# A change to a kernel

A Trainium2 kernel in raw Bass. Each change is traced through the code before it is run; then its result is given, and at the end why.

## The inputs

The reference program's inputs, by name, type and shape:

~~~text
L0_attn_x: float32 [8, 512, 128]
L0_attn_wq_w: float32 [128, 128]
L0_attn_wq_b: float32 [128]
L0_attn_wk_w: float32 [128, 128]
L0_attn_wk_b: float32 [128]
L0_attn_wv_w: float32 [128, 128]
L0_attn_wv_b: float32 [128]
L0_ffn_w1_w: float32 [512, 128]
L0_ffn_w1_s: float32 [512]
L0_ffn_w2_w: float32 [512, 128]
L0_ffn_w2_s: float32 [512]
L0_ffn_h1_w: float32 [512, 512]
L0_ffn_h1_s: float32 [512]
L0_ffn_h2_w: float32 [512, 512]
L0_ffn_h2_s: float32 [512]
L0_ffn_w3_w: float32 [128, 512]
L0_ffn_w3_s: float32 [128]
L1_attn_Wq: float32 [128, 128]
L1_attn_Wk: float32 [128, 128]
L1_attn_Wv: float32 [128, 128]
L1_attn_Wo: float32 [128, 128]
L1_ffn_w_gate: float32 [352, 128]
L1_ffn_w_up: float32 [352, 128]
L1_ffn_w_down: float32 [128, 352]
L2_attn_norm_w: float32 [128]
L2_attn_Wq: float32 [128, 128]
L2_attn_bq: float32 [128]
L2_attn_Wk: float32 [128, 128]
L2_attn_bk: float32 [128]
L2_attn_Wv: float32 [128, 128]
L2_attn_bv: float32 [128]
L2_attn_Wo: float32 [128, 128]
L2_attn_bo: float32 [128]
L2_ffn_wqkv: float32 [2, 128, 1536]
L2_ffn_q_scale: float32 [2, 64]
L2_ffn_k_scale: float32 [2, 64]
L2_ffn_wo: float32 [2, 512, 128]
L2_ffn_ln_g: float32 [2, 128]
L2_ffn_ln_b: float32 [2, 128]
L2_ffn_w1: float32 [2, 128, 682]
L2_ffn_b1: float32 [2, 682]
L2_ffn_w2: float32 [2, 341, 128]
L2_ffn_b2: float32 [2, 128]
L3_attn_Wk: float32 [32, 128]
L3_attn_Wv: float32 [32, 128]
L3_attn_Wq: float32 [32, 128]
L3_attn_Wo: float32 [128, 32]
L3_attn_ckw: float32 [32, 4]
L3_attn_ckb: float32 [32]
L3_attn_cvw: float32 [32, 4]
L3_attn_cvb: float32 [32]
L3_attn_cqw: float32 [32, 4]
L3_attn_cqb: float32 [32]
L3_attn_mW1: float32 [32, 32]
L3_attn_mW2: float32 [32, 32]
L3_attn_aW: float32 [32, 128]
L3_attn_ab: float32 [32]
L3_attn_eW: float32 [32, 128]
L3_attn_eb: float32 [32]
L3_attn_tW: float32 [32, 128]
L3_attn_tb: float32 [32]
L3_attn_norm_g: float32 [128]
L3_attn_gW: float32 [128, 128]
L3_attn_gb: float32 [128]
L3_ffn_w12: float32 [8, 512, 128]
L3_ffn_w3: float32 [8, 128, 256]
L3_ffn_gate_w: float32 [8, 128]
~~~

## The kernel

This version passes the check below. Parts that the changes do not touch are left out, as marked.

~~~python
from contextlib import ExitStack
import numpy as np
import concourse.bass as bass
from concourse import mybir
F32 = mybir.dt.float32
BF16 = mybir.dt.bfloat16
U32 = mybir.dt.uint32
ALU = mybir.AluOpType
ACT = mybir.ActivationFunctionType
AX = mybir.AxisListType
P = 128
BATCH, T, D = 8, 512, 128
NT = T // P
H, HD = 16, 8
NG = H // 4
EPS_LN = 1e-5
NEG = -1.0e30
HID0 = 512
I1, BLK = 352, 16
INNER, LH, LD, WIN, HID2 = 512, 8, 64, 64, 341
DM, CH = 32, 64
# ... lines 22 to 28 stand in the diff
    def tick(self, ins):
        self.n += 1
        ins.then_inc(self.sem, 1)
    def wait(self):
        if self.n:
            self.eng.wait_ge(self.sem, self.n)
    def do(self, ins):
        self.tick(ins)
        self.wait()
class Kit:
    def __init__(self, nc, ctx):
        self.nc = nc
        self.pool = [ctx.enter_context(nc.semaphore(f"sig{i}")) for i in range(POOL)]
        self.saved = ctx.enter_context(nc.semaphore("parts_saved"))
        self.spread = [ctx.enter_context(nc.semaphore(f"quad_spread{g}")) for g in range(NG)]
        self.factor_stored = ctx.enter_context(nc.semaphore("factor_stored"))
        self.late_landed = ctx.enter_context(nc.semaphore("late_landed"))
        first = self.pool[0].num
        assert [s.num for s in self.pool + [self.saved] + self.spread + [self.factor_stored]] == list(
            range(first, first + POOL + NG + 2))
    def clear(self, spread=False):
        first = self.pool[0].num
        self.nc.vector.sem_clear(range(first, first + (POOL + NG + 2 if spread else POOL)))
        self.nc.all_engine_barrier()
NAMED = {}
def sbuf(nc, ctx, name, shape, dt=F32):
    NAMED[name] = NAMED.get(name, 0) + 1
    if NAMED[name] > 1:
        name = f"{name}_{NAMED[name]}"
    return ctx.enter_context(nc.sbuf_tensor(name, shape, dt))
def keep_busy(nc, K, bank, n):
    for _ in range(n):
        nc.tensor.matmul(K.ps[:, bank, :], K.identb[:, :], K.filler[:, :], start=True, stop=True)
def fp4_blocks(nc, ch, V, Q, a, acc, sc, rs, npart, n):
    nb = n // BLK
    v = V.rearrange("p (b k) -> p b k", k=BLK)
    q = Q.rearrange("p (b k) -> p b k", k=BLK)
    A = a[0:npart, 0:n]
    C = acc[0:npart, 0:n]
    s, r = sc[0:npart, 0:nb], rs[0:npart, 0:nb]
    ch.do(nc.vector.tensor_reduce(s, v, AX.X, ALU.max, apply_absolute_value=True))
    yield
    ch.do(nc.vector.tensor_scalar(s, s, 1.0 / 6.0, 1e-12, ALU.mult, ALU.max))
    yield
    ch.do(nc.vector.reciprocal(r, s))
    yield
    ch.do(nc.vector.tensor_tensor(A.rearrange("p (b k) -> p b k", k=BLK), v,
                                  r.unsqueeze(2).to_broadcast([npart, nb, BLK]), ALU.mult))
    yield
    ch.do(nc.vector.scalar_tensor_tensor(A, A, -1.0, A, ALU.mult, ALU.max))
    yield
    ch.do(nc.vector.tensor_scalar(C, A, 5.0, 2.0, ALU.is_gt, ALU.mult))
    yield
    ch.do(nc.vector.scalar_tensor_tensor(C, A, 3.5, C, ALU.is_gt, ALU.add))
    yield
    ch.do(nc.vector.scalar_tensor_tensor(C, A, 2.5, C, ALU.is_gt, ALU.add))
    yield
    ch.do(nc.vector.tensor_scalar(C, C, 2.0, None, ALU.mult))
    yield
    for mid in (1.75, 1.25, 0.75, 0.25):
        ch.do(nc.vector.scalar_tensor_tensor(C, A, mid, C, ALU.is_gt, ALU.add))
        yield
    ch.do(nc.vector.tensor_scalar(A, V, 0.0, 2.0, ALU.is_ge, ALU.mult))
    yield
    ch.do(nc.vector.scalar_tensor_tensor(A, A, 1.0, C, ALU.subtract, ALU.mult))
    yield
    ch.do(nc.vector.tensor_scalar(s, s, 0.5, None, ALU.mult))
    yield
    ch.do(nc.vector.tensor_tensor(q, A.rearrange("p (b k) -> p b k", k=BLK),
                                  s.unsqueeze(2).to_broadcast([npart, nb, BLK]), ALU.mult))
    yield
def quantize_weights(nc, K, w, q, scr, ch, quantized):
    values = w[:, :, :].rearrange("p c d -> p (c d)")
    for _ in fp4_blocks(nc, ch, values, q[:, :, :].rearrange("p c d -> p (c d)"), *scr, P, 9 * D):
        pass
    nc.vector.engine_nop().then_inc(quantized, 1)
def weight_turns(K, q):
    turns = []
    for m in range(2):
        for c in range(3):
# ... lines 109 to 119 left out
def gated_layer_norm(nc, K):
    silu_done, vec, var_ready, rstd_ready, xn_ready, turned, evac = K.pool[0:7]
    with nc.Block() as block:
# ... lines 123 to 146 left out
        def _(pe):
            keep_busy(nc, K, 3, 18)
# ... lines 149 to 151 left out
            keep_busy(nc, K, 3, 3)
# ... lines 153 to 158 left out
def prepare(nc, K, layer, beside=None, then=None):
# ... lines 160 to 166 left out
    with ExitStack() as tmp:
# ... lines 168 to 172 left out
        with nc.Block() as block:
# ... lines 174 to 269 left out
            def _(pe):
                keep_busy(nc, K, 3, 13)
# ... lines 272 to 274 left out
                if rms:
                    keep_busy(nc, K, 3, 9)
# ... lines 277 to 295 left out
                else:
# ... lines 297 to 303 left out
                    if not rms:
                        keep_busy(nc, K, 3, 34)
# ... lines 306 to 371 left out
def attention(nc, K, causal, wo=None, bo=None, combine=True, beside=None, after_store=False):
    (scored, reduced, turned, hi_ready, lo_ready, masked, rows, scored2, exped, weighed, oT_ready, oturned, vec,
# ... lines 374 to 398 left out
        _, maxima, second, _, _ = at_step(s)
        uses += [("maxima", g) for g in maxima] + [("second", m) for m in second]
    place = {use: i for i, use in enumerate(uses)}
    def bank(*use):
        return 2 + place[use] % 3
    with ExitStack() as tmp:
# ... lines 405 to 409 left out
        with nc.Block() as block:
            @block.tensor
            def _(pe):
# ... lines 413 to 434 left out
                def second_scores(m):
                    g, (k, j) = m // 16, divmod(m % 16, 4)
                    h, b = 4 * g + j, bank("second", m)
# ... lines 438 to 444 left out
                for s in range(STEPS):
                    first, maxima, second, weigh, back = at_step(s)
                    for g in maxima:
                        pe.wait_ge(reduced, PER * (g + 1))
                        bank_read("maxima", g)
                        for t in range(NT):
                            mm = nc.tensor.transpose(K.ps[0:4, bank("maxima", g), t * P:(t + 1) * P],
# ... lines 452 to 459 left out
                    for n, m in zip((first + [None, None])[0:2], (second + [None, None])[0:2]):
                        if n is not None:
                            first_scores(n)
                            if causal and s < LAG:
                                keep_busy(nc, K, 3, 1)
                        if m is not None:
                            second_scores(m)
                            if causal and s > 8 * NG + 1:
                                keep_busy(nc, K, 0, 1)
                    for q in weigh:
# ... lines 470 to 481 left out
                        mm.then_inc(weighed, 1)
# ... lines 483 to 494 left out
                keep_busy(nc, K, 3, 8 if causal else 12)
            @block.scalar
            def _(act):
                for s in range(-beside.BEFORE, STEPS):
                    _, maxima, second, weigh, _ = at_step(s)
                    for g in maxima:
# ... lines 501 to 503 left out
                        nc.scalar.activation(mparts[:, g % 2, 0, :], K.ps[0:4, bank("maxima", g), :],
                                             ACT.Identity).then_inc(hi_ready, 1)
                    for m in second:
                        k = m % 16 // 4
                        q = m // 4
                        if q >= QUADS:
                            act.wait_ge(weighed, q - QUADS + 1)
                        act.wait_ge(scored2, m + 1)
                        q0 = k * P if causal else 0
                        nc.scalar.activation(probs[:, 4 * (q % QUADS) + m % 4, q0:T], K.ps[:, bank("second", m), q0:T],
                                             ACT.Exp, scale=scale).then_inc(exped, 1)
                    for q in weigh:
                        g, k = divmod(q, NT)
                        if k == NT - 1:
                            act.wait_ge(weighed, q + 1)
# ... lines 519 to 550 left out
            def _(dve):
                ch = Chain(dve, vec)
                def lower_parts(maxima):
                    for g in maxima:
                        dve.wait_ge(hi_ready, g + 1)
                        nc.vector.tensor_tensor(mparts[:, g % 2, 1, :], K.ps[0:4, bank("maxima", g), :],
# ... lines 557 to 599 left out
        K.clear(spread=True)
# ... lines 601 to 603 left out
        self.nc, self.K = nc, K
# ... lines 605 to 614 left out
        nc, K = self.nc, self.K
# ... lines 616 to 645 left out
        nc, K = self.nc, self.K
# ... lines 647 to 664 left out
        nc, K = self.nc, self.K
# ... lines 666 to 682 left out
        self.nc, self.K = nc, K
# ... lines 684 to 691 left out
        nc, K = self.nc, self.K
# ... lines 693 to 728 left out
        nc, K = self.nc, self.K
# ... lines 730 to 746 left out
        nc, K = self.nc, self.K
# ... lines 748 to 750 left out
        for _ in fp4_blocks(nc, ch, K.xn[:, :, :].rearrange("p t d -> p (t d)"),
                            self.xq[:, :, :].rearrange("p t d -> p (t d)"), *self.scr, P, NT * D):
# ... lines 753 to 764 left out
        for _ in fp4_blocks(nc, ch, flat, flat, *self.scr, P, NT * I1):
# ... lines 766 to 768 left out
def copy_shifted(nc, K, turned, shifted, bank):
    def scalar(act):
        act.wait_ge(turned, 1)
        nc.scalar.activation(K.shT[0:64, :], K.ps[0:64, bank, :], ACT.Identity).then_inc(shifted, 1)
    def vector(dve):
        nc.vector.memset(K.shT[64:128, 0:1], 0.0)
        dve.wait_ge(turned, 1)
        nc.vector.tensor_copy(K.shT[64:128, 1:T], K.ps[64:128, bank, 0:T - 1]).then_inc(shifted, 1)
    return scalar, vector
def local_qkv(nc, K, ctx, L):
# ... lines 779 to 790 left out
    def tensor(pe, banks_free=None):
# ... lines 792 to 795 left out
        if banks_free:
            keep_busy(nc, K, 3, 12)
            banks_free()
        pe.wait_ge(shifted, 2)
        def project(t):
            if t >= 2:
                if t == 2:
                    keep_busy(nc, K, 6, 8)
# ... lines 804 to 820 left out
        for t in range(NT):
            if t + 2 < NT:
                project(t + 2)
            if t:
                pe.wait_ge(v_copied, 3)
                keep_busy(nc, K, 2, 8)
# ... lines 827 to 898 left out
def local_attention(nc, K, L):
    (scored, lowered, exped, zeroed, summed, inverted, scaled, turned, copied, kept, weighed, oT_ready,
# ... lines 901 to 903 left out
    with ExitStack() as tmp:
# ... lines 905 to 909 left out
        with nc.Block() as block:
            @block.tensor
            def _(pe):
# ... lines 913 to 946 left out
                def weigh(p):
# ... lines 948 to 959 left out
                    mm.then_inc(weighed, 1)
# ... lines 961 to 980 left out
            def _(dve):
# ... lines 982 to 995 left out
                def copy(w):
# ... lines 997 to 999 left out
                    if p >= 2 and u == 0:
                        dve.wait_ge(weighed, p - 1)
# ... lines 1002 to 1016 left out
            def _(act):
# ... lines 1018 to 1028 left out
                def copy(w):
# ... lines 1030 to 1032 left out
                    if p >= 2 and u == 0:
                        act.wait_ge(weighed, p - 1)
                    nc.scalar.activation(pT[:, p % 2, 1, first * P:(first + n) * P], K.ps[:, 5, 0:n * P],
                                         ACT.Identity).then_inc(kept, 1)
                def output(p):
                    act.wait_ge(weighed, p + 1)
# ... lines 1039 to 1058 left out
class Glu(Beside):
# ... lines 1060 to 1062 left out
        self.nc, self.K, self.L = nc, K, L
# ... lines 1064 to 1073 left out
    def tensor(self, pe):
        nc, K, L = self.nc, self.K, self.L
# ... lines 1076 to 1085 left out
        keep_busy(nc, K, 3, 12)
# ... lines 1087 to 1113 left out
        nc, K, L = self.nc, self.K, self.L
# ... lines 1115 to 1144 left out
        nc, K = self.nc, self.K
# ... lines 1146 to 1150 left out
        nc, K, L = self.nc, self.K, self.L
# ... lines 1152 to 1165 left out
    K.v_tm = sbuf(nc, ctx, "v_tm", [P, NT, INNER])
    K.qT = sbuf(nc, ctx, "qT", [P, LH // 2, T])
    K.kT = sbuf(nc, ctx, "kT", [P, LH // 2, T])
    K.oT = sbuf(nc, ctx, "oT2", [P, LH // 2, T])
# ... lines 1170 to 1189 left out
def experts(nc, K, b, next_x):
# ... lines 1191 to 1194 left out
    with ExitStack() as tmp:
# ... lines 1196 to 1211 left out
        with nc.Block() as block:
            @block.tensor
            def _(pe):
# ... lines 1215 to 1249 left out
                keep_busy(nc, K, 0, 14)
# ... lines 1251 to 1402 left out
        K = Kit(nc, ctx)
        K.ps = ctx.enter_context(nc.psum_tensor("banks", [P, 8, 512], F32))
        K.x_d = nc.dram_tensor("x_scratch", [BATCH, T, D], F32, kind="Internal").ap()
        K.fac_d = nc.dram_tensor("factor_scratch", [BATCH, T, D], F32, kind="Internal").ap()
        K.parts_d = nc.dram_tensor("parts_scratch", [2, 3, H * HD, T], BF16, kind="Internal").ap()
        K.ones_d = nc.dram_tensor("ones_scratch", [2, H, T], BF16, kind="Internal").ap()
        K.kvq_d = nc.dram_tensor("kvq_scratch", [BATCH, 96, T], F32, kind="Internal").ap()
        K.aet_d = nc.dram_tensor("aet_scratch", [BATCH, 96, T], F32, kind="Internal").ap()
        def sb(name, shape, dt=F32, c=ctx):
            return sbuf(nc, c, name, shape, dt)
        K.ident = sb("ident", [P, P])
        K.neghalf = sb("neghalf", [P, 2 * NT * LH])
        K.stats = sb("stats", [P, NT, 6])
        K.mv = sb("mv", [P, NT, 2])
        K.var = sb("var", [P, NT])
        K.rstd = sb("rstd", [P, NT])
# ... lines 1419 to 1422 left out
def batch_loop(nc, K, ctx, A, out):
    def sb(name, shape, dt=F32):
        return sbuf(nc, ctx, name, shape, dt)
# ... lines 1426 to 1436 left out
    K.w0_qkv = whole("w0_qkv", loads=soon)
    K.b0_qkv = whole("b0_qkv", bc=True, loads=soon)
    K.w0_1, K.w0_2, K.w0_h1, K.w0_h2, K.w0_3 = [
        whole(n, loads=soon) for n in ("w0_1", "w0_2", "w0_h1", "w0_h2", "w0_3")]
    K.s0_1, K.s0_2, K.s0_h1, K.s0_h2 = [whole(n, loads=soon) for n in ("s0_1", "s0_2", "s0_h1", "s0_h2")]
    K.s0_3 = whole("s0_3", bc=True, loads=soon)
    K.w1_q, K.w1_k, K.w1_v, K.w1_o = [whole(n) for n in ("w1_q", "w1_k", "w1_v", "w1_o")]
    K.w_gu = sb("w_gu", [P, 2 * I1])
    K.w_down = sb("w_down", [P, 3, D])
    K.w2_q, K.w2_k, K.w2_v, K.w2_ao = [whole(n) for n in ("w2_q", "w2_k", "w2_v", "w2_ao")]
    K.b2_q, K.b2_k = whole("b2_q"), whole("b2_k")
    K.b2_v, K.b2_ao, K.rmsw = [whole(n, bc=True) for n in ("b2_v", "b2_ao", "rmsw")]
    K.w2_qkv, K.w2_o, K.w2_up, K.w2_down, K.b2_up, K.b2_down, K.ln2_g, K.ln2_b = [], [], [], [], [], [], [], []
# ... lines 1450 to 1462 left out
    K.w3_up, K.w3_down, K.w3_gate, K.w3_kvq, K.w3_aet, K.w3_g = [
        whole(n) for n in ("w3_up", "w3_down", "w3_gate", "w3_kvq", "w3_aet", "w3_g")]
    K.g3_b, K.norm3 = whole("g3_b", bc=True), whole("norm3", bc=True)
    K.conv_w, K.conv_b, K.b3_aet = whole("conv_w"), whole("conv_b"), whole("b3_aet")
    cos, sin = rope_tables()
    K.rope_cos = whole("rope_cos", nc.inline_tensor(cos, name="rope_cos_c").ap(), loads=soon)
    K.rope_sin = whole("rope_sin", nc.inline_tensor(sin, name="rope_sin_c").ap(), loads=soon)
    K.iota8 = whole("iota8", nc.inline_tensor(np.arange(E3, dtype=np.float32), name="iota8_c").ap(), bc=True)
    K.cosq, K.sinq, K.cosk, K.sink = [[sb(f"{n}{L}", [P, NT, LD]) for L in range(2)]
                                      for n in ("cosq", "sinq", "cosk", "sink")]
    K.x, K.xn, K.att, K.g = [sb(n, [P, NT, D]) for n in ("x", "xn", "att", "g")]
    K.v32 = sb("v32", [P, NT, H, 32])
    K.xnT = sb("xnT", [P, T])
    K.identb = sb("identb", [P, P], BF16)
    K.filler = sb("filler", [P, T], BF16)
    K.mask_q = sb("mask_q", [P, P], BF16)
    K.mask_k = sb("mask_k", [P, P], BF16)
    K.mask_bands = sb("mask_bands", [P, 3, P + WIN], BF16)
    soon.insert(0, (K.x[:, :, :], x_tiles(0)))
    with ExitStack() as tmp:
# ... lines 1483 to 1498 left out
        K.late_loads = len(late)
        turns = weight_turns(K, q4)
        first_landed, soon_landed, filled, vec, pvec, quantized, turned, copied = K.pool[0:8]
        with nc.Block() as block:
# ... lines 1503 to 1517 left out
            def _(pool):
                ch = Chain(pool, pvec)
                nc.gpsimd.memset(ones[:, :, :], 1.0).then_inc(filled, 1)
                nc.gpsimd.memset(K.filler[:, :], 1.0)
# ... lines 1522 to 1538 left out
                        nc.vector.tensor_tensor(t[:, :, :], tabs[:, m, :, :],
                                                qks[:, L, m, :].unsqueeze(1).to_broadcast([P, NT, LD]), ALU.mult)
                dve.wait_ge(turned, len(turns))
                for _, _, ps, dst in turns:
                    nc.vector.tensor_copy(dst, ps).then_inc(copied, 1)
            @block.tensor
            def _(pe):
                pe.wait_ge(quantized, 1)
                for src, n, ps, _ in turns:
                    nc.tensor.transpose(ps, src, K.ident[0:n, 0:n]).then_inc(turned, 1)
        K.clear()
    with nc.Fori(0, BATCH) as b:
        def rows():
            c = ExitStack()
            K.qs = sbuf(nc, c, "qs", [P, H, T], BF16)
            K.ks = sbuf(nc, c, "ks", [P, H, T], BF16)
            return c
        with rows():
            with ExitStack() as prep:
                K.parts = sbuf(nc, prep, "parts", [P, 2, 3, T], BF16)
                ffn = TernaryFfn(nc, K, prep).start(nc)
                prepare(nc, K, 0, beside=ffn)
                attention(nc, K, False, beside=ffn, after_store=True)
        with rows():
            with ExitStack() as prep:
                K.parts = sbuf(nc, prep, "parts", [P, 2, 3, T], BF16)
                ffn = Fp4Ffn(nc, K, prep).start(nc)
                prepare(nc, K, 1, beside=ffn)
                attention(nc, K, True, K.w1_o, beside=ffn)
        with ExitStack() as two:
            K.xr, K.y = [sbuf(nc, two, n, [P, NT, D]) for n in ("xr", "y")]
            K.shT = sbuf(nc, two, "shT", [P, T])
            with ExitStack() as prep:
                K.xrT = sbuf(nc, prep, "xrT", [P, T])
                K.parts = sbuf(nc, prep, "parts", [P, 2, 3, T], BF16)
                local_buffers(nc, K, prep)
                with ExitStack() as scratch:
                    prepare(nc, K, 2, then=local_qkv(nc, K, scratch, 0))
                    K.clear()
                local_attention(nc, K, 0)
            with rows() as both:
                attention(nc, K, True, K.w2_ao, K.b2_ao, combine=False, beside=Glu(nc, K, both, 0, False))
            local_sublayer(nc, K, 1)
            with ExitStack() as tmp:
                run_alone(nc, K, Glu(nc, K, tmp, 1, True))
            gated_layer_norm(nc, K)
        with ExitStack() as three:
            K.y = sbuf(nc, three, "y3", [P, NT, D])
            experts(nc, K, b, x_tiles(b + 1))
def memory(nc, K, ctx, A, out):
    def sb(name, shape, dt=F32):
        return sbuf(nc, ctx, name, shape, dt)
    G, J, R = 2, 4, 4
    wo, mw, mean_w, blocks = sb("wo3", [P, J, D]), sb("mw", [P, 3, 32]), sb("mean_w", [96, 3, CH]), sb("blocks", [P, 1, J, CH])
    aet = sb("aet_in", [96, BATCH, T])
    k_in, v_in, q_f = [sb(n, [P, G, T]) for n in ("k_all", "v_all", "q_all")]
    k_f, v_f, nth_s = [sb(n, [P, NCH, P]) for n in ("k", "v", "nth")]
    x = sb("x_back", [P, BATCH, NT, D])
    om_et, Es, C = sb("om_et", [P, 2, J, T]), sb("Es", [P, J, T]), sb("C", [P, J, T])
    om, et = om_et[:, 0, :, :], om_et[:, 1, :, :]
    fac = om_et[:, :, :, :].rearrange("p m j (t d) -> p (m j) t d", d=D)
    om_s, et_s, Ea, imp, A_s, B_s = [
        sb(n, [P, G, T]) for n in ("om_s", "et_s", "E_all", "impulse", "A_all", "B_all")]
    k_t, v_t = [sb(n, [P, NCH, P]) for n in ("k_tok", "v_tok")]
    ksq = sb("k_squares", [P, NCH, P])
    nth_t, k_sum = [sb(n, [P, NCH, J]) for n in ("nth_tok", "k_sum")]
    ident2 = sb("ident2", [P, CH])
    W, S, Wd, Sd, WS = [sb(n, [P, 2, G, 32]) for n in ("W", "S", "W_decayed", "S_decayed", "S_share")]
    W2 = sb("W2", [P, G, 32])
    W1T_bd, W2T_bd = [sb(n, [P, R, G, P]) for n in ("W1T_bd", "W2T_bd")]
    S_bd = sb("S_bd", [P, R, 2, G, P])
    W2_bd = sb("W2_bd", [P, 1, G, P])
    sg_f, sg_t, sg_r, h_t, dp_f, z_sq, hr, hra, hrb, ds, dst = [
        sb(n, [P, P]) for n in ("sg_f", "sg_t", "sg_r", "h_tok", "dp", "dz_sq", "hr", "hr_a", "hr_b",
                                "ds", "ds_part")]
    h_f, hp_sq = sb("h", [P, R, P]), sb("hp_sq", [P, 2, P])
    q_bd, hr_bd = sb("q_bd", [P, G, J, NCH, CH]), sb("hr_bd", [P, G, J, CH])
    qa, qb = sb("q_a", [P, G, T]), sb("q_b", [P, G, T])
    dzp, uw = sb("dz_dp", [P, 2, P]), sb("u_w", [P, R, 2, P])
    ec = sb("ec", [P, 2, J, 2, 32])
# ... lines 1619 to 1624 stand in the diff
    sq, part = v_in, k_in[:, :, :].rearrange("p n (j d) -> p n j d", d=D)
    ss, rstd = sb("out_ss", [P, 2, J]), sb("out_rstd", [P, 2, J])
    mean = np.full((96, 3, CH), 0.0, np.float32)
    for m in range(3):
        mean[32 * m:32 * m + 32, m, :] = 1.0 / 32
    block = np.ascontiguousarray(np.kron(np.eye(J, dtype=np.float32), np.ones((32, CH), np.float32)).reshape(P, 1, J, CH))
    consts = [(blocks[:, :, :, :], nc.inline_tensor(block, name="blocks_c").ap())]
    for j in range(J):
        q = slice(32 * j, 32 * j + 32)
        consts += [(wo[q, j, :], A["w3_o"]), (mw[q, :, :], A["mem_w"])]
    (const_in, kvq_in, x_in, meant, om_ready, et_ready, spread, sp_act, sp_dve, k_turned, v_turned, t_copied, n_turned,
     nth_ready, vec, ident_set, z_fdone, z_tdone, sgf, sgt, h_done, ht_done, ds_done, pf_done, pt_done, dp_done,
# ... lines 1637 to 1643 stand in the diff
    j32 = lambda t: t.rearrange("p (j d) -> p j d", d=32)
    units = lambda c: {4: [(0, 0)], 5: [(0, 1)], 6: [(1, 0)], 7: [(1, 1)]}.get(c, [])
    out_bank = lambda i: 1 if i in (5, 7) else 7
    order = [(t, g) for t in range(NT) for g in range(G)]
    first_bd = lambda t, n: t[:, n, :, :].rearrange("p g (j n) -> p g j n", n=32)
    diagonal = lambda src: src.unsqueeze(2).to_broadcast([P, G, J, 32])
    mask = blocks[:, :, :, 0:32].to_broadcast([P, G, J, 32])
    with nc.Block() as block:
        @block.sync
        def _(sp):
            sp.wait_ge(K.factor_stored, 16)
    K.clear()
    with nc.Block() as block:
        @block.sync
        def _(sp):
            sp.dma_start(mean_w[:, :, :], nc.inline_tensor(mean, name="mean_c").ap()).then_inc(mean_in, 16)
            for b in (0, 4, 1, 5, 2, 6, 3, 7):
                sp.dma_start(aet[:, b, :], K.aet_d[b, :, :]).then_inc(aet_in[b % 4], 16)
            sp.wait_ge(wo_clear, 1)
            for i, (dst_, src) in enumerate(consts):
                sp.dma_start(dst_, src).then_inc(const_in, 16)
            sp.wait_ge(nth_ready, 1)
            for b in range(BATCH):
                sp.dma_start(x[:, b, :, :], K.x_d[b, :, :].rearrange("(t p) d -> p t d", p=P)).then_inc(x_in, 16)
                sp.dma_start(fac[:, b, :, :], K.fac_d[b, :, :].rearrange("(t p) d -> p t d", p=P)).then_inc(x_in, 16)
            for i, (t, g) in enumerate(order):
                sp.wait_ge(y_done, i + 1)
                sp.dma_start(out[4 * g:4 * g + 4, t * P:(t + 1) * P, :].rearrange("j p d -> p j d"),
                             x[:, 4 * g:4 * g + 4, t, :]).then_inc(stored, 16)
            sp.wait_ge(stored, 16 * len(order))
        @block.scalar
        def _(act):
            for m, dst_ in enumerate((k_in, v_in, q_f)):
                src = K.kvq_d[:, 32 * m:32 * m + 32, :].rearrange("(g j) p t -> j p g t", j=J)
                for j in range(J):
                    act.dma_start(dst_[32 * j:32 * j + 32, :, :], src[j]).then_inc(q_in if m == 2 else kvq_in, 16)
            act.wait_ge(bd_clear, 2)
            for j in range(J):
                for g in range(G):
                    act.dma_start(q_bd[32 * j:32 * j + 32, g, j, :, :],
                                  K.kvq_d[4 * g + j, 64:96, :].rearrange("p (c t) -> p c t", t=CH)).then_inc(q_in, 16)
            nc.scalar.activation(sg_r[:, 0:4], K.ident[:, 0:4], ACT.Sigmoid).then_inc(warmed, 1)
            for j in range(J):
                act.wait_ge(meant, 2 * j + 1)
                nc.scalar.activation(om[:, j, :], K.ps[:, 2 * j, :], ACT.Identity, scale=-0.1,
                                     bias=1.0).then_inc(om_ready, 1)
            for g in range(G):
                act.wait_ge(spread, 3 * g + 1)
                nc.scalar.activation(om_s[:, g, :], K.ps[:, 3 * g, :], ACT.Identity, scale=-0.1,
                                     bias=1.0).then_inc(sp_act, 1)
                act.wait_ge(spread, 3 * g + 3)
                nc.scalar.activation(nth_s[:, :, g * CH:(g + 1) * CH],
                                     K.ps[:, 3 * g + 2, :].rearrange("p (c t) -> p c t", t=CH), ACT.Identity,
                                     scale=-0.02).then_inc(sp_act, 1)
            for n in range(2):
                act.wait_ge(k_turned, n + 1)
                nc.scalar.activation(k_t[:, 4 * n:4 * n + 4, :], K.ps[:, 6 + n, :].rearrange("p (c d) -> p c d", d=P),
                                     ACT.Identity).then_inc(t_copied, 1)
            for n in range(2):
                act.wait_ge(v_turned, n + 1)
                nc.scalar.activation(v_t[:, 4 * n:4 * n + 4, :], K.ps[:, 6 + n, :].rearrange("p (c d) -> p c d", d=P),
                                     ACT.Identity).then_inc(t_copied, 1)
            def keep(c):
                act.wait_ge(r_done, c + 1)
                nc.scalar.activation(at(ret, c), K.ps[:, 5:7, 0:CH], ACT.Identity).then_inc(kept, 1)
            def squares(i):
                act.wait_ge(o_done, i + 1)
                nc.scalar.activation(sq[:, i % 2, :], K.ps[:, out_bank(i), :], ACT.Square).then_inc(sq_done, 1)
            def scale(i):
                act.wait_ge(rs_done, i + 1)
                if i >= 2:
                    act.wait_ge(y_done, i - 1)
                for j in range(J):
                    nc.scalar.activation(part[:, i % 2, j, :], K.ps[:, out_bank(i), j * D:(j + 1) * D], ACT.Identity,
                                         scale=rstd[:, i % 2, j:j + 1]).then_inc(part_done, 1)
            def gate(c):
                act.wait_ge(zr_done, c + 1)
                nc.scalar.activation(g2(sg_r[:, :]), K.ps[:, 5:7, 0:CH], ACT.Sigmoid).then_inc(sgr, 1)
            def spread_retrieved(c):
                act.wait_ge(hr_done, c + 1)
                if c:
                    act.wait_ge(g2_done, c)
                else:
                    act.wait_ge(bd_clear, 3)
                for j in range(J):
                    q = slice(32 * j, 32 * j + 32)
                    nc.scalar.activation(hr_bd[q, :, j, :], g2(hr[:, :])[q, :, :], ACT.Identity).then_inc(hbd_done, 1)
            for c in range(NCH):
                act.wait_ge(z_fdone, c + 1)
                nc.scalar.activation(sg_f[:, :], K.ps[:, 0, 0:P], ACT.Sigmoid).then_inc(sgf, 1)
                act.wait_ge(z_tdone, c + 1)
                if c:
                    act.wait_ge(ds_done, c)
                nc.scalar.activation(sg_t[:, :], K.ps[:, 1, 0:P], ACT.Sigmoid).then_inc(sgt, 1)
                if c:
                    act.wait_ge(w2_turned, c)
                    for j in range(J):
                        q = slice(32 * j, 32 * j + 32)
                        nc.scalar.activation(W2_bd[q, 0, :, q], W2[q, :, :], ACT.Identity).then_inc(w3_done, 1)
                act.wait_ge(ht_done, c + 1)
                nc.scalar.activation(hp_sq[:, 0, :], h_t[:, :], ACT.Square).then_inc(h_squared, 1)
                for t, g in units(c - 1):
                    scale(2 * t + g)
                if c >= 2:
                    spread_retrieved(c - 2)
                act.wait_ge(dp_done, 2 * c + 2)
                nc.scalar.activation(hp_sq[:, 1, :], dzp[:, 1, :], ACT.Square).then_inc(p_squared, 1)
                if c:
                    act.wait_ge(s_done, c)
                    for j in range(J):
                        q = slice(32 * j, 32 * j + 32)
                        nc.scalar.activation(S_bd[q, c % R, :, :, q].rearrange("p m g d -> p (m g) d"),
                                             S[q, :, :, :].rearrange("p m g d -> p (m g) d"), ACT.Identity).then_inc(s_bd, 1)
                if c >= 3:
                    keep(c - 3)
                for t, g in units(c):
                    squares(2 * t + g)
                if c >= 1:
                    gate(c - 1)
            scale(3)
            spread_retrieved(NCH - 2)
            keep(NCH - 3)
            gate(NCH - 1)
            for i in (4, 5):
                squares(i)
            spread_retrieved(NCH - 1)
            keep(NCH - 2)
            for i in (4, 5):
                scale(i)
            keep(NCH - 1)
            for i in (6, 7):
                squares(i)
            for i in (6, 7):
# ... lines 1777 to 1782 stand in the diff
                for m in range(2):
                    for g in range(G):
                        mm = nc.tensor.matmul(K.ps[64 * g:64 * g + 64, 2 * j + m, :], mean_w[:, m, :], aet[:, 4 * g + j, :],
                                              start=True, stop=True, tile_position=(0, 64 * g))
                    mm.then_inc(meant, 1)
            for g in range(G):
                for m in range(3):
                    bank = 3 * g + m
                    pe.wait_ge((om_ready, et_ready)[bank % 2], bank // 2 + 1)
                    for j in range(J):
                        mm = nc.tensor.matmul(K.ps[32 * j:32 * j + 32, bank, :], mean_w[:, m, 0:32], aet[:, 4 * g + j, :],
                                              start=True, stop=True, tile_position=(0, 32 * j))
                    mm.then_inc(spread, 1)
            pe.wait_ge(laid_out, 2)
            pe.wait_ge(om_ready, J)
            pe.wait_ge(et_ready, J)
            for src, turned, used in ((k_f, k_turned, 0), (v_f, v_turned, 2)):
                for c in range(NCH):
                    if used and c % 4 == 0:
                        pe.wait_ge(t_copied, c // 4 + 1)
                    mm = nc.tensor.transpose(K.ps[:, 6 + c // 4, c % 4 * P:(c % 4 + 1) * P], src[:, c, :], K.ident[:, :])
                    if c % 4 == 3:
                        mm.then_inc(turned, 1)
            pe.wait_ge(sp_act, 4)
            pe.wait_ge(sp_dve, 2)
# ... lines 1808 to 1815 stand in the diff
                                          queries[:, g, :, :], start=True, stop=True,
                                          tile_position=(0, 64 * g))
                mm.then_inc(done, 1)
            def retrieve(c, W_bd, a, b, m, weights, done):
                for g in range(G):
                    o = K.ps[:, 5 + g, 0:CH]
                    nc.tensor.matmul(o, W_bd[:, c % R, g, :], a[:, g, :], start=True, stop=False)
                    nc.tensor.matmul(o, S_bd[:, c % R, m, g, :], b[:, g, :], start=False, stop=False)
                for g in range(G):
                    for j in range(J):
                        mm = nc.tensor.matmul(K.ps[32 * j:32 * j + 32, 5 + g, 0:CH],
                                              uw[64 * g:64 * g + 64, c % R, m, 32 * j:32 * j + 32],
                                              weights[64 * g:64 * g + 64, j, :], start=False, stop=True,
                                              tile_position=(64 * g, 32 * j))
                mm.then_inc(done, 1)
            def first_products(c):
                pe.wait_ge(q_in, 16 * (J + BATCH))
                if c:
                    pe.wait_ge(m1_done, c)
                if c >= 3:
                    pe.wait_ge(m2_done, c - 2)
                products(k_f[:, c, :], q_bd[:, :, :, c, :], g1_done)
            def first_retrieval(c):
                pe.wait_ge(qab_done, 2)
                pe.wait_ge(m1_done, c + 1)
                pe.wait_ge(uw_done, c + 1)
                if c:
                    pe.wait_ge(s_bd, J * c)
                if c >= 2:
                    pe.wait_ge(kept, c - 1)
                retrieve(c, W1T_bd, at(qa, c), at(qb, c), 0, m1[:, c % R, :, :], zr_done)
            def second_products(c):
                pe.wait_ge(hbd_done, J * (c + 1))
                pe.wait_ge(m1_done, min(c + 3, NCH))
                if c >= NCH - 3 and c:
                    pe.wait_ge(m2_done, c)
                products(h_f[:, c % R, :], hr_bd, g2_done)
            def second_retrieval(c):
                pe.wait_ge(hab_done, 2 * c + 2)
                pe.wait_ge(m2_done, c + 1)
                pe.wait_ge(hr_done, min(c + 2, NCH))
                if c:
                    pe.wait_ge(kept, c)
                retrieve(c, W2T_bd, g2(hra[:, :]), g2(hrb[:, :]), 1, m2, r_done)
            def project(i):
                t, g = order[i]
                pe.wait_ge(kept, 2 * t + 2)
                if i >= 6:
                    pe.wait_ge(part_done, 4 * (i - 1))
                elif i and i != 5:
                    pe.wait_ge(part_done, 4 * i)
                nc.tensor.matmul(K.ps[:, out_bank(i), :], ret[:, g, t * P:(t + 1) * P], wo[:, :, :].rearrange("p j d -> p (j d)"),
                                 start=True, stop=True).then_inc(o_done, 1)
            for c in range(NCH):
                pe.wait_ge(w1_done, c + 1)
                for g in range(G):
                    mm = nc.tensor.matmul(K.ps[:, 0, g * CH:(g + 1) * CH], W1T_bd[:, c % R, g, :],
                                          k_f[:, c, g * CH:(g + 1) * CH], start=True, stop=True)
                mm.then_inc(z_fdone, 1)
                for g in range(G):
# ... lines 1876 to 1881 stand in the diff
                pe.wait_ge(w2_done, c + 1)
                for g in range(G):
                    mm = nc.tensor.matmul(K.ps[:, 2, g * CH:(g + 1) * CH], W2T_bd[:, c % R, g, :],
                                          h_f[:, c % R, g * CH:(g + 1) * CH], start=True, stop=True)
                mm.then_inc(pf_done, 1)
                pe.wait_ge(ht_done, c + 1)
                for g in range(G):
                    mm = nc.tensor.matmul(K.ps[64 * g:64 * g + 64, 1, 0:P], h_f[:, c % R, g * CH:(g + 1) * CH],
                                          W2T_bd[:, c % R, g, :], start=True, stop=True, tile_position=(0, 64 * g))
                mm.then_inc(pt_done, 1)
                pe.wait_ge(dp_done, 2 * c + 1)
                pe.wait_ge(w3_done, 1 + J * c)
                for g in range(G):
                    mm = nc.tensor.matmul(K.ps[64 * g:64 * g + 64, 0, 0:P], dp_f[:, g * CH:(g + 1) * CH],
                                          W2_bd[:, 0, g, :], start=True, stop=True, tile_position=(0, 64 * g))
                mm.then_inc(dh_done, 1)
                first_products(c)
                if c >= 3:
                    second_retrieval(c - 3)
                for t, g in units(c):
                    project(2 * t + g)
# ... lines 1903 to 1908 stand in the diff
                        half = slice(64 * g, 64 * g + 64)
                        for j in range(J):
                            mm = nc.tensor.matmul(K.ps[32 * j:32 * j + 32, 2 + g, m * 64:(m + 1) * 64],
                                                  keys_s[half, m, 32 * j:32 * j + 32],
                                                  ec[half, m, j, :, :].rearrange("p x d -> p (x d)"),
                                                  start=(m == 0), stop=(m == 1),
                                                  tile_position=(64 * g, 32 * j))
# ... lines 1916 to 1921 stand in the diff
            for i in (4, 5):
                project(i)
            second_products(NCH - 2)
            second_retrieval(NCH - 2)
            second_products(NCH - 1)
            second_retrieval(NCH - 1)
            for i in (6, 7):
                project(i)
# ... lines 1930 to 1935 stand in the diff
            nc.gpsimd.memset(S_bd[:, :, :, :, :], 0.0).then_inc(bd_clear, 1)
            pool.wait_ge(ident_set, 2)
            nc.gpsimd.tensor_copy(C[:, :, :].rearrange("p j (c t) -> p (j c) t", t=CH),
                                  ident2[:, :].unsqueeze(1).to_broadcast([P, J * NCH, CH])).then_inc(ident_set, 1)
            pool.wait_ge(kvq_in, 16 * 2 * J)
            nc.gpsimd.tensor_copy(chunks(k_f), k_in[:, :, :].rearrange("p g (c t) -> p g c t", t=CH)).then_inc(laid_out, 1)
            nc.gpsimd.tensor_copy(chunks(v_f), v_in[:, :, :].rearrange("p g (c t) -> p g c t", t=CH)).then_inc(laid_out, 1)
            def retrieved_shares(c):
                pool.wait_ge(hr_done, c + 1)
                if c:
                    pool.wait_ge(r_done, c)
                nc.gpsimd.tensor_tensor(g2(hra[:, :]), g2(hr[:, :]), at(A_s, c), ALU.mult).then_inc(hab_done, 1)
                nc.gpsimd.tensor_tensor(g2(hrb[:, :]), g2(hr[:, :]), at(B_s, c), ALU.mult).then_inc(hab_done, 1)
            def inverse_root(i):
                pool.wait_ge(ss_done, i + 1)
                nc.gpsimd.tensor_tensor(rstd[:, i % 2, :], ss[:, i % 2, :], K.neghalf[:, 0:J],
                                        ALU.pow).then_inc(rs_done, 1)
            def add(i):
                t, g = order[i]
                pool.wait_ge(part_done, 4 * i + 4)
                pool.wait_ge(x_in, 16 * 2 * BATCH)
                nc.gpsimd.tensor_tensor(part[:, i % 2, :, :], part[:, i % 2, :, :], fac[:, 4 * g:4 * g + 4, t, :],
                                        ALU.mult).then_inc(weighed, 1)
                pool.wait_ge(weighed, i + 1)
                nc.gpsimd.tensor_tensor(x[:, 4 * g:4 * g + 4, t, :], x[:, 4 * g:4 * g + 4, t, :], part[:, i % 2, :, :],
                                        ALU.add).then_inc(y_done, 1)
            for c in range(NCH):
                pool.wait_ge(z_tdone, c + 1)
                if c >= 3:
                    retrieved_shares(c - 3)
                for t, g in units(c - 2):
                    add(2 * t + g)
                pool.wait_ge(n2_done, c + 1)
                nc.gpsimd.tensor_tensor(gain[:, :], n2[:, :], K.neghalf[:, 0:J], ALU.pow).then_inc(pow_done, 1)
                if c == 0:
                    pool.wait_ge(q_in, 16 * (J + BATCH))
                    for share, coefficient in ((qa, A_s), (qb, B_s)):
                        pool.wait_ge(ab_ready, 2)
                        nc.gpsimd.tensor_tensor(share[:, :, :], q_f[:, :, :], coefficient[:, :, :], ALU.mult).then_inc(qab_done, 1)
                for t, g in units(c):
                    inverse_root(2 * t + g)
            retrieved_shares(NCH - 3)
            add(2)
            retrieved_shares(NCH - 2)
            for i in (4, 5):
                inverse_root(i)
            add(3)
            retrieved_shares(NCH - 1)
            for i in (4, 5):
                add(i)
            for i in (6, 7):
                inverse_root(i)
            for i in (6, 7):
                add(i)
        @block.vector
        def _(dve):
            ch = Chain(dve, vec)
            by_chunk = lambda t: t[:, :, :].rearrange("p n (c t) -> p (n c) t", t=CH)
            flat = lambda t: t[:, :, :].rearrange("p n t -> p (n t)")
            nc.vector.memset(wo[:, :, :], 0.0).then_inc(wo_clear, 1)
            nc.vector.tensor_copy(ident2[0:64, :], K.ident[0:64, 0:64]).then_inc(ident_set, 1)
            nc.vector.tensor_copy(ident2[64:128, :], K.ident[64:128, 64:128]).then_inc(ident_set, 1)
            ch.tick(nc.vector.memset(S[:, :, :, :], 0.0))
            ch.tick(nc.vector.memset(imp[:, :, :], 0.0))
            dve.wait_ge(const_in, 16 * len(consts))
            for m in range(2):
                ch.tick(nc.vector.tensor_copy(W[:, m, :, :], mw[:, m, :].unsqueeze(1).to_broadcast([P, G, 32])))
            ch.tick(nc.vector.tensor_copy(W2[:, :, :], mw[:, 2, :].unsqueeze(1).to_broadcast([P, G, 32])))
            ch.wait()
            for bd, src, done in ((W1T_bd, W[:, 0, :, :], w1_done), (W2T_bd, W[:, 1, :, :], w2_done),
                                  (W2_bd, W2[:, :, :], w3_done)):
                nc.vector.tensor_tensor(first_bd(bd, 0), diagonal(src), mask, ALU.mult).then_inc(done, 1)
            for j in range(J):
                dve.wait_ge(meant, 2 * j + 2)
                nc.vector.tensor_scalar(et[:, j, :], K.ps[:, 2 * j + 1, :], 0.9, 0.05, ALU.mult,
                                        ALU.add).then_inc(et_ready, 1)
            for g in range(G):
                dve.wait_ge(spread, 3 * g + 2)
                nc.vector.tensor_scalar(et_s[:, g, :], K.ps[:, 3 * g + 1, :], 0.9, 0.05, ALU.mult,
                                        ALU.add).then_inc(sp_dve, 1)
# ... lines 2016 to 2023 left out
            dve.wait_ge(t_copied, 2)
# ... lines 2025 to 2038 left out
            dve.wait_ge(bd_clear, 4)
# ... lines 2040 to 2070 left out
            for c in range(NCH):
# ... lines 2072 to 2083 left out
                nc.vector.tensor_tensor(g2(dp_f[:, :]), g2(K.ps[:, 2, 0:P]), g2(v_f[:, c, :]),
                                               ALU.subtract).then_inc(dp_done, 1)
                dve.wait_ge(pt_done, c + 1)
                nc.vector.tensor_tensor(dzp[:, 1, :], K.ps[:, 1, 0:P], v_t[:, c, :],
                                               ALU.subtract).then_inc(dp_done, 1)
                dve.wait_ge(dp_done, 2 * c + 2)
# ... lines 2090 to 2094 left out
                dve.wait_ge(p_squared, c + 1)
# ... lines 2096 to 2140 left out
                nc.vector.tensor_tensor(S[:, :, :, :], Sd[:, :, :, :], new[:, :, :, 0, :], ALU.add).then_inc(s_done, 1)
                dve.wait_ge(s_done, c + 1)
# ... lines 2143 to 2223 left out
~~~

## The check

Each version is built for the chip and then run in the instruction-level simulator with its race detector on. The run must end, and the outputs must be finite and agree with the reference within bounds. A version can fail by a data race, a semaphore race, a deadlock, NaN or inf, wrong values, a read of memory that it has not written, or a refusal by the build. The simulator fills memory that was never written with NaN and refuses most reads of bytes that still belong to an earlier tile. The race detector takes semaphore waits and drains, with what follows from them, as order. Queue order serves between TensorE's matmuls and transposes, except in the row-tile case below; on another engine it does not order a compute instruction's write after an earlier compute instruction's read, whatever the distance. It also counts as data races, when nothing orders them, two engines on one PSUM bank and 32-partition quadrant, reads included; two matmuls from different row tiles of one tiling mode into one bank and quadrant; and two Pool instructions in which different Q7 cores both read or both write the same 16 partitions, the cores being counted from each operand's start partition. A wait on an engine's compute instruction covers its earlier compute instructions. Most reads of SBUF or PSUM bytes last written under another tensor's name are refused, padding included.

## Change 1, to the kernel above

~~~diff
--- before.py
+++ after.py
@@ -22,7 +22,7 @@
 E3, H3 = 8, 256
 NCH = T // CH
 PREPARED = -11
-POOL = 67
+POOL = 68
 class Chain:
     def __init__(self, eng, sem):
         self.eng, self.sem, self.n = eng, sem, 0
@@ -1619,6 +1619,7 @@
     m1, m2 = sb("m1", [P, R, J, CH]), sb("m2", [P, J, CH])
     hp, z_sum, n2, gain, sc = [sb(n, [P, J]) for n in ("hp", "z_sum", "n2", "gain", "sc")]
     hp_sum = sb("hp_sum", [P, 2, J])
+    filler = sb("memory_filler", [P, T], BF16)
     ends = sb("ends", [P, 2, NCH, J])
     keys_s = sb("keys_scaled", [P, 2, P])
     ret = sb("ret", [P, G, T])
@@ -1637,7 +1638,7 @@
      dh_done, n2_done, pow_done, ec_done, uw_done, upd_done, w1_done, w2_done, w3_done, s_done, s_bd, qab_done,
      g1_done, m1_done, zr_done, sgr, hr_done, hab_done, g2_done, m2_done, r_done, kept, o_done, sq_done, ss_done,
      rs_done, y_done, part_done, stored, laid_out, ab_ready, wo_clear, hbd_done, w2_turned, h_squared,
-     p_squared, weighed, bd_clear, mean_in, q_in, warmed) = K.pool[0:67]
+     p_squared, weighed, bd_clear, mean_in, q_in, warmed, filler_set) = K.pool[0:68]
     aet_in = K.spread
     at = lambda t, c: t[:, :, c * CH:(c + 1) * CH]
     g2 = lambda t: t.rearrange("p (g t) -> p g t", g=G)
@@ -1777,6 +1778,11 @@
                 scale(i)
         @block.tensor
         def _(pe):
+            def busy(bank, n):
+                for _ in range(n):
+                    nc.tensor.matmul(K.ps[:, bank, :], filler[:, 0:P], filler[:, :], start=True, stop=True)
+            pe.wait_ge(filler_set, 1)
+            busy(7, 16)
             pe.wait_ge(mean_in, 16)
             for j in range(J):
                 pe.wait_ge(aet_in[j], 32)
@@ -1808,8 +1814,9 @@
             for c in range(NCH):
                 mm = nc.tensor.transpose(K.ps[:, 4 + c // 4, c % 4 * P:(c % 4 + 1) * P], nth_s[:, c, :], K.ident[:, :])
             mm.then_inc(n_turned, 1)
+            pe.wait_ge(t_copied, 4)
+            busy(7, 8)
             pe.wait_ge(nth_ready, 1)
-            pe.wait_ge(t_copied, 4)
             def products(keys, queries, done):
                 for g in range(G):
                     mm = nc.tensor.matmul(K.ps[64 * g:64 * g + 64, 4, 0:J * CH].rearrange("p (j t) -> p j t", t=CH), keys[:, g * CH:(g + 1) * CH],
@@ -1876,6 +1883,9 @@
                     mm = nc.tensor.matmul(K.ps[64 * g:64 * g + 64, 1, 0:P], k_f[:, c, g * CH:(g + 1) * CH],
                                           W1T_bd[:, c % R, g, :], start=True, stop=True, tile_position=(0, 64 * g))
                 mm.then_inc(z_tdone, 1)
+                if c:
+                    pe.wait_ge(s_done, c)
+                busy(3, 3)
                 if c >= 3:
                     second_products(c - 3)
                 pe.wait_ge(h_done, c + 1)
@@ -1903,6 +1913,8 @@
                 if c + 1 == NCH:
                     first_retrieval(c - 1)
                     continue
+                pe.wait_ge(dp_done, 2 * c + 2)
+                busy(1, 4)
                 for m in range(2):
                     pe.wait_ge(ec_done, 2 * c + m + 1)
                     for g in range(G):
@@ -1916,6 +1928,7 @@
                 mm.then_inc(upd_done, 1)
                 if c >= 1:
                     first_retrieval(c - 1)
+                busy(1, 2)
             second_products(NCH - 3)
             second_retrieval(NCH - 3)
             first_retrieval(NCH - 1)
@@ -1930,6 +1943,7 @@
         @block.gpsimd
         def _(pool):
             chunks = lambda t: t[:, :, :].rearrange("p c (g t) -> p g c t", g=G)
+            nc.gpsimd.memset(filler[:, :], 1.0).then_inc(filler_set, 1)
             nc.gpsimd.memset(q_bd[:, 0, :, :, :], 0.0).then_inc(bd_clear, 1)
             nc.gpsimd.memset(q_bd[:, 1, :, :, :], 0.0).then_inc(bd_clear, 1)
             nc.gpsimd.memset(hr_bd[:, :, :, :], 0.0).then_inc(bd_clear, 1)
~~~

### Trace

1. The hunks in order:
 - `POOL` goes from 67 to 68, so one more semaphore is allocated and cleared.
 - A new SBUF tensor `memory_filler` is added, [128, 512] BF16, 1024 bytes per partition.
 - `filler_set` is unpacked as the last name of `K.pool[0:68]`.
 - TensorE gets `busy(bank, n)`, a wait on `filler_set`, and 16 matmuls into bank 7.
 - `t_copied >= 4` moves ahead of `nth_ready`, with 8 matmuls into bank 7 between them.
 - After `z_tdone`: wait `s_done >= c` if `c`, then 3 matmuls into bank 3.
 - Before the update: wait `dp_done >= 2*c + 2`, then 4 matmuls into bank 1.
 - After the update and `first_retrieval(c - 1)`: 2 matmuls into bank 1.
 - Pool memsets the filler first and increments `filler_set`.

2. Semaphores. The old unpack took 67 names and one is added, so 68 meet `K.pool[0:68]`. The Kit assertion compares against `first + POOL + NG + 2`, and both sides grow by one. Kit now holds 68 + 1 + 4 + 1 + 1 = 75 semaphores, and the Trainium skill's overview gives 256 per core. `clear` uses `POOL`, so it covers index 67. Memory calls `K.clear()`, with its barrier, before its main block. `filler_set` has one incrementer, the Pool memset, and one waiter, at value 1.

3. Space per partition, in bytes.
 - `wo, mw, mean_w, blocks` 4224; `aet` 16384 gives 20608.
 - Three inputs 12288 and three laid-out tiles 12288 give 45184.
 - `x` 16384, `om_et` 16384, `Es` and `C` 16384 give 94336.
 - The six [2, 512] tiles, 24576, give 118912; `k_t, v_t, ksq` 12288 give 131200.
 - `nth_t, k_sum, ident2` 512, five W/S tiles 2560 and `W2` 256 give 134528.
 - `W1T_bd, W2T_bd` 8192, `S_bd` 8192, `W2_bd` 1024 give 151936.
 - Eleven [P, P] tiles 5632, `h_f` 2048, `hp_sq` 1024 give 160640.
 - `q_bd` 16384, `hr_bd` 2048, `qa, qb` 8192 give 187264.
 - `dzp, uw` 5120, `ec` 2048, `m1, m2` 5120 give 199552.
 - Small tiles 80 + 32, `ends` 256, `keys_s` 1024, `ret` 4096, `ss, rstd` 64 give 205104.
 - The filler brings 206128. The printed outer tiles (`ident` 512, `neghalf` 256, the rest 160) bring 207056.
 About 208 KiB is usable by the Trainium skill's SBUF page. About 5,800 bytes remain for padding and lines 1419 to 1422, which are left out. No overflow shows.

4. Filler contents. `nc.gpsimd.memset(filler[:, :], 1.0).then_inc(filler_set, 1)` writes all 128 partitions and 512 columns under this name. `pe.wait_ge(filler_set, 1)` precedes every read, and nothing rewrites it. The memset waits for nothing, so no cycle arises. Both operands are BF16 in SBUF, the stationary one 128 by 128, and the output is 512 fp32, one bank. That is legal.

5. First `busy(7, 16)`. Does another engine hold bank 7? ACT's first PSUM reads wait on `meant`, and so does DVE's `et` loop; both are incremented by later TensorE work. Pool cannot touch PSUM. The next writer of bank 7 is the mean matmul with j = 3, m = 1, a TensorE instruction from row 0 with `start=True`. No conflict.

6. `busy(7, 8)`. Earlier readers of bank 7 are DVE's `et[:, 3, :]`, covered by `et_ready >= J`, and ACT's copies `K.ps[:, 6 + n, :]` with n = 1. The last of these is the fourth `t_copied`, now waited first. The `nth` transposes use banks 4 and 5. Could the moved wait form a cycle? The four copies need `k_turned` and `v_turned`, already issued by TensorE, and before them `meant` and `spread` products and Pool's `bd_clear` memsets. The next use of bank 7 is `project(0)`, long after. Closed.

7. `busy(3, 3)` at c = 0 has no wait. Earlier bank 3 users are `et[:, 1]` (bank 3, `et_ready`), and `om_s[:, 1]` from `K.ps[:, 3 * g, :]`, the third `sp_act`. TensorE has waited `sp_act >= 4` and `et_ready >= J`. No printed line reads bank 3 afterwards before an update.

8. `busy(3, 3)` at c = 1, 4, 7. The update writes banks 2 and 3 through `2 + g`. DVE reads them as `new`; the visible reader is `nc.vector.tensor_tensor(S..., Sd..., new[:, :, :, 0, :], ALU.add).then_inc(s_done, 1)`. In DVE trip c-1 this makes `s_done` equal c, exactly the value TensorE awaits at trip c. The wait covers earlier DVE instructions. Another reader of `new`, for W at index 1, should exist in lines 2096 to 2140 or after 2143; these are left out. TensorE has additionally waited `w1_done >= c + 1` by then, which needs the updated W. No printed read follows `s_done`.

9. Can the new `s_done` wait deadlock? At c = 1 it needs DVE trip 0 through the S add, which needs `upd_done` 1 from TensorE trip 0. At c = 7 it needs 7, from trip 6, the last trip with an update; trip 7 takes `continue`. The S add of trip c-1 stands before anything DVE does in trip c. TensorE work newly held back is `second_products(c - 3)` and the later stages of trip c. ACT waits the same `s_done >= c` in trip c. No printed wait makes the earlier DVE trip need the held work.

10. Flags in bank 3. The update has `start=(m == 0), stop=(m == 1)` and writes separate 64-column ranges for m = 0 and m = 1. The filler sets every written bit. By the Trainium skill's PSUM page, a start clears the bits of the whole bank in the quadrants written. The m = 0 matmuls for all four j clear all four quadrants of bank 3, so m = 1 overwrites columns 64 to 127 and does not add to filler values. The numbers stay right.

11. Row tiles in bank 3. The update with g = 1 uses rows from 64 and the filler uses the full 128 rows. Going from update to filler, `s_done` follows `upd_done`, so completion is ordered. Going from filler to update, the modes differ, so the rule for different row tiles of one mode is not met. Between them the chain pf → `dp_done` also intervenes: `dp_done >= 2*c + 2` follows `pt_done`, incremented by a later matmul, and matmuls complete in program order. Closed with completion order.

12. `busy(1, 4)`. Bank 1 holds the token-side z, read by ACT into `sg_t`, then `pt`, which overwrites it after `ht_done >= c + 1`. The `pt` result is read by `dzp[:, 1, :]`, the second `dp_done` of the trip: value 2 at c = 0, 8 at c = 3, 14 at c = 6. The new wait names it. ACT's square reads `dzp`, in SBUF. `dp_done` needs pf and pt, already issued; no cycle shows. `out_bank` yields 1 only for i = 5 and 7, projected after the loop.

13. `busy(1, 2)`. No writer with readers has touched bank 1 since step 12: the update uses 2 and 3 and the retrieval 5 and 6. The next trip's z product writes bank 1 with `start=True` from row 0, in TensorE order, and only then increments `z_tdone`. ACT's read waits for that. At c = 7 neither group runs, so `project(5)` meets no filler.

14. Pool neighbours: the filler memset and the `q_bd` memset touch different tensors, both from partition 0, so each core keeps its own 16 partitions.

15. Weighing. The riskiest new access is the write of bank 3 beside DVE's reads of the update. It is closed by `s_done >= c` together with the earlier `w1_done >= c + 1`, apart from unseen DVE lines. Bank 1 is closed by `dp_done`, bank 7 by `t_copied >= 4`. No printed line carries a fault; the forecast is a pass.

Verdict before the run: it passes the check (chance of passing: 87 in 100).

### Result

The version passed the check. It also gave the right result on a Trainium2 chip.

## Why change 1 passed

A near version failed with a data race:

~~~text
RaceCondition: Single-core race (core 0)
WRITE(B_all) without proper synchronization with prior op READ(filler) which is PE instruction #14476, but this WRITE is only synchronized with PE instructions through #14470.
Prior Instruction I-6287 :  PE Matmult out=[dt.float32@banks_set+512:[[4096, 128], [1, 512]]] in=[dt.bfloat16@filler_set:[[512, 128], [1, 512]], dt.bfloat16@identb_set:[[128, 128], [1, 128]]] start_tensor_calc=True stop_tensor_calc=True tile_size=(128, 128) tile_position=(0, 0) 
[cut]
~~~

From that version to this one (the hunks that bear on the fault; 4 others are left out):

~~~diff
--- before.py
+++ after.py
@@ -1620,4 +1620,5 @@
     hp, z_sum, n2, gain, sc = [sb(n, [P, J]) for n in ("hp", "z_sum", "n2", "gain", "sc")]
     hp_sum = sb("hp_sum", [P, 2, J])
+    filler = sb("memory_filler", [P, T], BF16)
     ends = sb("ends", [P, 2, NCH, J])
     keys_s = sb("keys_scaled", [P, 2, P])
@@ -1778,5 +1779,9 @@
         @block.tensor
         def _(pe):
-            keep_busy(nc, K, 7, 16)
+            def busy(bank, n):
+                for _ in range(n):
+                    nc.tensor.matmul(K.ps[:, bank, :], filler[:, 0:P], filler[:, :], start=True, stop=True)
+            pe.wait_ge(filler_set, 1)
+            busy(7, 16)
             pe.wait_ge(mean_in, 16)
             for j in range(J):
@@ -1910,5 +1915,5 @@
                     continue
                 pe.wait_ge(dp_done, 2 * c + 2)
-                keep_busy(nc, K, 1, 4)
+                busy(1, 4)
                 for m in range(2):
                     pe.wait_ge(ec_done, 2 * c + m + 1)
@@ -1924,5 +1929,5 @@
                 if c >= 1:
                     first_retrieval(c - 1)
-                keep_busy(nc, K, 1, 2)
+                busy(1, 2)
             second_products(NCH - 3)
             second_retrieval(NCH - 3)
@@ -1939,4 +1944,5 @@
         def _(pool):
             chunks = lambda t: t[:, :, :].rearrange("p c (g t) -> p g c t", g=G)
+            nc.gpsimd.memset(filler[:, :], 1.0).then_inc(filler_set, 1)
             nc.gpsimd.memset(q_bd[:, 0, :, :, :], 0.0).then_inc(bd_clear, 1)
             nc.gpsimd.memset(q_bd[:, 1, :, :, :], 0.0).then_inc(bd_clear, 1)
~~~

The filler could most easily have broken through the lifetime of its SBUF bytes. `K.filler = sb("filler", [P, T], BF16)` is allocated in `batch_loop`'s context. In the near version `memory` still read it through `keep_busy`. The message names PE instruction #14476 reading `filler`, and a write of `B_all` synchronized with PE only through #14470. `B_all` is one of `memory`'s own tensors, so its bytes overlapped the old filler's. That context therefore had very likely closed already; the lines that close it are left out. The output `+512` with 512 columns points to bank 1, so the read is likely one of the `keep_busy(nc, K, 1, ...)` calls.

This version allocates `filler = sb("memory_filler", [P, T], BF16)` beside `B_all`, so the two are live together and get separate bytes. Both matmul operands in `busy` come from it, so `identb` is no longer read there either. `nc.gpsimd.memset(filler[:, :], 1.0).then_inc(filler_set, 1)` writes it under its own name, and `pe.wait_ge(filler_set, 1)` orders that write before every read.

The deciding rule is in the message and the check: a write over bytes that another engine reads needs order after that read. The printed hunks change no bank. In this version the PSUM side is kept by `pe.wait_ge(t_copied, 4)`, `pe.wait_ge(s_done, c)` and `pe.wait_ge(dp_done, 2 * c + 2)`.

The trace in hindsight. The forecast was right. Step 4 decided it: the filler is written under its own name, waited for, and rewritten by nothing. It did not note that `K.filler` belongs to `batch_loop`'s context, which is what the near version ran into. The recount gives 206128 bytes with the filler, 207056 with the printed outer tiles and about 5,800 left. Steps 3, 8 and 9 rested partly on left-out lines: outer tiles, DVE's other reads of the update, and the `s_done` chain. The result settles these for the check: the build found space, no race on bank 3 was reported, and the run ended. The chip run, reported separately, also gave the right result.

To carry over. When filler matmuls are added to a later phase, check which context owns their SBUF operands and whether that phase's own tensors can take those bytes; a reader on another engine is safe with an operand that stays allocated through the phase and with order, such as a wait, after the write that fills it.
